# A change to a kernel

A Trainium2 kernel in Tile for eight cores. Each change is traced through the code before it is run; then its result is given, and at the end why.

## The inputs

From the reference program:

~~~python
kernel_name = 'mk_flamingo_gated_d2_seqx_r8_593f73'
~~~

The reference program's inputs, by name, type and shape, before any split over the cores:

~~~text
x: bfloat16 [16, 128, 128]
ctx_1024: bfloat16 [16, 77, 128]
fside_BxS2_0: bfloat16 [16, 77]
g_xattn: bfloat16 [2]
g_ffn: bfloat16 [2]
L0_xattn_W_out: bfloat16 [128, 128]
L0_xattn_b_out: bfloat16 [128]
L0_ffn_expert_sel: bfloat16 [16, 128]
L0_ffn_keys: bfloat16 [16, 128, 32]
L0_ffn_values: bfloat16 [16, 32, 128]
L0_ffn_route_scale: bfloat16 [1]
L1_xattn_Wq: bfloat16 [128, 1024]
L1_xattn_Wk: bfloat16 [128, 1024]
L1_xattn_Wv: bfloat16 [128, 1024]
L1_xattn_Wo: bfloat16 [1024, 128]
L1_ffn_Wg: bfloat16 [8, 128]
L1_ffn_W1: bfloat16 [8, 128, 512]
L1_ffn_b1: bfloat16 [8, 512]
L1_ffn_W2: bfloat16 [8, 512, 128]
L1_ffn_b2: bfloat16 [8, 128]
~~~

## The kernel

This version passes the check below.

~~~python
import numpy as np
import concourse.bass as bass
from concourse import mybir
from concourse.libnrt import (
    PhysicalAddress,
    get_dma_mask_from_physical,
    logical_to_physical_core_id,
)
F16 = mybir.dt.float16
B16 = mybir.dt.bfloat16
F32 = mybir.dt.float32
ACT = mybir.ActivationFunctionType
ALU = mybir.AluOpType
AX = mybir.AxisListType
ENG = mybir.EngineType
NQ = 128
S2 = 77
D = 128
NB = 2
H = 16
HD = 64
E1 = 16
E2 = 8
HID = 512
CAP = 538.0
EPS = 1e-5
SHARD = ("core_a", "core_b", "hbm")
def input_shard_spec():
    return {
        "x": (SHARD, None, None),
        "ctx_1024": (SHARD, None, None),
        "fside_BxS2_0": (SHARD, None),
    }
def _behind(tc, later, earlier):
    tc.add_manual_dep(
        later.ins,
        earlier.ins.name,
        mybir.DependencyInfo(mybir.DependencyClass.NoSync, mybir.DependencyReason.DATA),
        reason="issue order",
    )
class _InOrder:
    def __init__(self, tc, eng):
        self.tc, self.eng, self.hold, self.last = tc, eng, False, None
    def __getattr__(self, name):
        f = getattr(self.eng, name)
        def call(*a, **k):
            i = f(*a, **k)
            if self.hold and self.last is not None:
                _behind(self.tc, i, self.last)
            self.last = i
            return i
        return call
def kernel(tc, ins, outs):
    nc = tc.nc
    T_ = _InOrder(tc, nc.tensor)
    mm = T_.matmul
    tr = T_.transpose
    V_ = _InOrder(tc, nc.vector)
    A_ = nc.scalar
    P_ = nc.gpsimd
    h16 = lambda a: np.ascontiguousarray(a).astype(np.float16)
    eye = np.eye(128, dtype=np.float32)
    cen = eye - 1.0 / 128
    ones = np.ones((128, 128), np.float32)
    tok = np.arange(128) % 64 * 2 + np.arange(128) // 64
    perm = (np.arange(128)[:, None] == tok[None, :]).astype(np.float32)
    cst_d = nc.inline_tensor(h16(np.concatenate([eye, cen, perm, ones], axis=1)), name="cst")
    upper = (tok[:, None] < tok[None, :]).astype(np.float32)
    hsel_np = np.zeros((128, H, S2), np.float32)
    for h in range(H):
        hsel_np[h, h, :] = -1.0
    ex_np = np.zeros((128, 4, 128), np.float32)
    for c in range(4):
        for p in range(128):
            ex_np[c * 4 + p // 32, c, p] = 1.0
    cst2_d = nc.inline_tensor(
        h16(np.concatenate([upper, ex_np.reshape(128, -1), hsel_np.reshape(128, -1)], axis=1)), name="cst2"
    )
    low_np = np.zeros((8, 8, 128), np.float32)
    for p in range(8):
        low_np[p, :p, :] = 1.0
    low_d = nc.inline_tensor(h16(low_np), name="lowranks")
    with (
        tc.sbuf_pool(name="w", bufs=1) as W,
        tc.sbuf_pool(name="h", bufs=16) as HP,
        tc.psum_pool(name="ps", bufs=2) as PS,
        tc.manual_schedule(
            engines={ENG.Activation, ENG.Pool, ENG.SP}
        ),
    ):
        def psum(shape, tag, dtype=F32):
            return PS.tile(shape, dtype, name="ps" + tag, tag=tag)
        cnt_ = [0]
        def sb(shape, dtype=F16, name=None):
            cnt_[0] += 1
            return W.tile(shape, dtype, name=name or f"t{cnt_[0]}")
        ctx = sb([S2, NB, D], B16, "ctx")
        x0r = sb([NQ, NB, D], B16, "x0r")
        x0 = sb([NQ, NB, D], B16, "x0")
        cst = sb([128, 512], F16, "cst")
        wout = sb([D, D], B16, "wout")
        gx = sb([1, 2], B16, "gx")
        gf = sb([1, 3], B16, "gf")
        bout = sb([1, D], B16, "bout")
        wq = sb([D, H * HD], B16, "wq")
        wk = sb([D, H * HD], B16, "wk")
        wv = sb([D, H * HD], B16, "wv")
        sel = sb([E1, D], B16, "sel")
        keys = sb([D, E1, 32], B16, "keys")
        vals = sb([128, 4, D], B16, "vals")
        wo = sb([128, 8, D], B16, "wo")
        cst2 = sb([128, 128 + 512 + H * S2], F16, "cst2")
        fs = sb([S2, NB], B16, "fs")
        wg = sb([E2, D], B16, "wg")
        b2 = sb([128, D], B16, "b2")
        lowm = sb([128, 128], F16, "lowm")
        w1 = sb([D, E2, HID], B16, "w1")
        w1b = sb([D, E2, HID], B16, "w1b")
        w2 = sb([128, E2, 4, D], B16, "w2")
        w1p = sb([D, E2, HID], F16, "w1p")
        nc.sync.dma_start(out=ctx[:], in_=ins["ctx_1024"].rearrange("b k d -> k b d"))
        A_.dma_start(out=cst[:], in_=cst_d[:, :])
        nc.sync.dma_start(out=x0r[:], in_=ins["x"].rearrange("b q d -> q b d"))
        A_.dma_start(out=wout[:], in_=ins["L0_xattn_W_out"][:, :])
        A_.preload_act_table_set("natural_log_exp_and_others")
        P_.dma_start(out=gx[:], in_=ins["g_xattn"][None, :])
        P_.dma_start(out=bout[:], in_=ins["L0_xattn_b_out"][None, :])
        P_.dma_start(out=gf[:, 0:2], in_=ins["g_ffn"][None, :])
        P_.dma_start(out=gf[:, 2:3], in_=ins["L0_ffn_route_scale"][None, :])
        nc.sync.dma_start(out=wq[:], in_=ins["L1_xattn_Wq"][:, :])
        nc.sync.dma_start(out=wk[:], in_=ins["L1_xattn_Wk"][:, :])
        nc.sync.dma_start(out=sel[:], in_=ins["L0_ffn_expert_sel"][:, :])
        nc.sync.dma_start(out=keys[:], in_=ins["L0_ffn_keys"].rearrange("e d h -> d e h"))
        nc.sync.dma_start(out=cst2[:], in_=cst2_d[:, :])
        nc.sync.dma_start(
            out=vals[:],
            in_=ins["L0_ffn_values"].rearrange("e h d -> (e h) d").rearrange("(c p) d -> p c d", p=128),
        )
        nc.sync.dma_start(out=wv[:], in_=ins["L1_xattn_Wv"][:, :])
        nc.sync.dma_start(out=wo[:], in_=ins["L1_xattn_Wo"].rearrange("(c p) d -> p c d", p=128))
        I, C, PM, ON = (cst[:, i * 128 : (i + 1) * 128] for i in range(4))
        U = cst2[:, 0:128]
        ex = cst2[:, 128:640].rearrange("p (c m) -> p c m", c=4)
        hsel = cst2[:, 640:].rearrange("p (h k) -> p h k", h=H)
        cnts = sb([128, E1], F16, "cnts")
        c16 = sb([NQ, NB, 128], F16, "c16")
        mycnt = sb([1, E1], F16, "mycnt")
        gath = [sb([64, 8, 2, D], B16, f"gath{b}") for b in range(NB)]
        xo = [sb([NQ, D], B16, f"xo{b}") for b in range(NB)]
        cw = sb([S2, NB, D + 1], F16, "cw")
        V = sb([S2, NB, H, HD + 1], F16, "V")
        wselp = sb([NQ, NB, 128], F16, "wselp")
        mpad = [sb([NQ, 128], F16, f"mpad{b}") for b in range(NB)]
        x3n = [sb([NQ, D], F16, f"x3n{b}") for b in range(NB)]
        epsb = sb([128, 1], F32, "epsb")
        half = sb([128, 1], F32, "half")
        z = sb([128, 512], F16, "z")
        I32 = sb([128, 128], F32, "I32")
        V_.memset(z[:], 0.0)
        V_.memset(epsb[:], EPS)
        V_.memset(half[:], -0.5)
        V_.memset(cw[:, :, D : D + 1], 1.0)
        P_.dma_start(out=fs[:], in_=ins["fside_BxS2_0"].rearrange("b k -> k b"), allow_slow_non_contiguous=True)
        P_.dma_start(out=wg[:], in_=ins["L1_ffn_Wg"][:, :])
        behind = lambda later, earlier: _behind(tc, later, earlier)
        def warm(ps, pin, n=512):
            m = min(pin.shape[-1], ps.shape[0])
            return mm(ps[0:m, 0:n], lhsT=pin[:, 0:m], rhs=z[0 : pin.shape[0], 0:n], start=True, stop=True)
        def copy(eng, dst, src):
            return A_.copy(dst, src) if eng is A_ else V_.tensor_copy(dst, src)
        def stats(xs, dst):
            st = sb([NQ, 6], F32)
            V_.bn_stats(st[:], xs)
            return V_.bn_aggr(dst, st[:])
        def rstd_act(mv, rs):
            ln = sb(list(rs.shape), F32)
            A_.activation(ln[:], mv, ACT.Ln, bias=epsb[:])
            A_.activation(rs, ln[:], ACT.Exp, scale=-0.5)
        wqT = sb([128, 8, D], F16, "wqT")
        KT = sb([128, 8, NB * S2], F16, "KT")
        G = sb([D, H, NB * S2], F16, "G")
        G4 = G[:].rearrange("p h (b k) -> p h b k", b=NB)
        ctxT = sb([D, NB, S2], F16, "ctxT")
        ctxTf = ctxT[:].rearrange("p b k -> p (b k)")
        fs32 = sb([S2, NB], F32)
        pre = {}
        def wq_mm(g, tag):
            ps = pre["wq", g] = psum([128, 4, D], tag)
            for j in range(4):
                c = g * 4 + j
                i_ = mm(ps[:, j], lhsT=wq[:, c * 128 : (c + 1) * 128], rhs=C, start=True, stop=True)
                if g == 0 and j == 0:
                    behind(i_, s_i)
        def wq_cp(g, eng):
            copy(eng, wqT[:, g * 4 : g * 4 + 4], pre["wq", g][:])
        CG = ((0, 3), (3, 3), (6, 2))
        def k_mm(i, tag):
            c0, n = CG[i]
            ps = pre["k", i] = psum([128, 3, NB * S2], tag)
            for j in range(n):
                c = c0 + j
                i_ = mm(ps[:, j], lhsT=wk[:, c * 128 : (c + 1) * 128], rhs=ctxTf, start=True, stop=True)
                if i < 2 and j == 0:
                    behind(i_, pt_i)
        def k_cp(i, eng):
            c0, n = CG[i]
            copy(eng, KT[:, c0 : c0 + n], pre["k", i][:, 0:n])
        def g_mm(par, i, tag):
            c0, n = CG[i]
            r = slice(par * 64, par * 64 + 64)
            ps = pre["g", par, i] = psum([128, 3, NB * S2], tag)
            for j in range(n):
                c = c0 + j
                i_ = mm(ps[:, j], lhsT=wqT[r, c, :], rhs=KT[r, c, :], start=True, stop=True)
                if (par, i) == (1, 0) and j == 0:
                    behind(i_, wt_i)
        def g_cp(par, i, eng):
            c0, n = CG[i]
            copy(eng, G[:].rearrange("p (c t) k -> p t c k", t=2)[:, par, c0 : c0 + n], pre["g", par, i][:, 0:n])
        def v_mm(b, g, tag):
            ps = psum([S2, 512], tag)
            ps = pre["v", b, g] = ps[:].rearrange("p (h d) -> p h d", d=HD)
            i_ = mm(ps[:].rearrange("p h d -> p (h d)"), lhsT=ctxT[:, b], rhs=wv[:, g * 512 : (g + 1) * 512], start=True, stop=True)
        def v_cp(b, g):
            A_.activation(V[:, b, g * 8 : g * 8 + 8, 0:HD], pre["v", b, g][:], ACT.Copy, scale=fs32[:, b : b + 1])
        P_.memset(wselp[:], 0.0)
        P_.memset(V[:, :, :, HD : HD + 1], 1.0)
        for b in range(NB):
            P_.memset(mpad[b][:], 0.0)
            P_.memset(x3n[b][:, 0:1], 1.0)
        P_.tensor_copy(fs32[:], fs[:])
        for t in (cnts, lowm, b2):
            P_.memset(t[:], 0.0)
        for b in range(NB):
            P_.memset(gath[b][:], 0.0)
        P_.memset(c16[:], 0.0)
        for i in range(6):
            warm(psum([128, 512], "O"), z[:, 0:128])
        ct_ps = psum([D, NB, S2], "A")
        for b in range(NB):
            mm(ct_ps[:, b], lhsT=ctx[:, b, :], rhs=I[0:S2, 0:S2], start=True, stop=True)
        V_.tensor_copy(ctxT[:], ct_ps[:])
        x0T = sb([128, NB, 128], F16, "x0T")
        xt_ps = psum([128, NB, 128], "T")
        for b in range(NB):
            mm(xt_ps[:, b], lhsT=x0r[:, b], rhs=PM, start=True, stop=True)
        xp_ps = psum([NQ, NB, D], "B")
        for b in range(NB):
            mm(xp_ps[:, b], lhsT=PM, rhs=x0r[:, b], start=True, stop=True)
        A_.copy(x0T[:], xt_ps[:])
        ccT = sb([D, NB, S2], F16, "ccT")
        cc_ps = psum([D, NB, S2], "A")
        mm(cc_ps[:], lhsT=C, rhs=ctxT[:], start=True, stop=True)
        A_.copy(ccT[:], cc_ps[:])
        woutT = sb([D, D], F16, "woutT")
        wt_ps = psum([D, 512], "B")
        for b in range(NB):
            warm(wt_ps, x0T[:, b], 256)
        wt_ps = wt_ps[:, 0:D]
        mm(wt_ps[:], lhsT=wout[:], rhs=I, start=True, stop=True)
        mv0 = sb([NQ, NB, 2], F32)
        rs0 = sb([NQ, NB], F32)
        for b in range(NB):
            st_last = stats(xp_ps[:, b], mv0[:, b])
        s_ps = psum([NQ, NB, S2], "T")
        for b in range(NB):
            s_i = mm(s_ps[:, b], lhsT=x0T[:, b], rhs=ccT[:, b], start=True, stop=True)
        gx_ps = psum([128, 2], "O")
        mm(gx_ps[:], lhsT=ON[0:1, :], rhs=gx[:], start=True, stop=True)
        ge = sb([128, 2], F32)
        A_.activation(ge[:], gx_ps[:], ACT.Exp, scale=2.0)
        rstd_act(mv0[:, :, 1], rs0[:])
        A_.copy(woutT[:], wt_ps[:])
        gxt = sb([128, 2], F32)
        V_.tensor_scalar(out=ge[:], in0=ge[:], scalar1=1.0, scalar2=None, op0=ALU.add)
        V_.reciprocal(gxt[:], ge[:])
        V_.tensor_scalar(out=gxt[:], in0=gxt[:], scalar1=-2.0, scalar2=1.0, op0=ALU.mult, op1=ALU.add)
        mx = sb([NQ, NB], F32)
        i_ = V_.tensor_reduce(out=mx[:], in_=s_ps[:], axis=AX.X, op=ALU.max)
        behind(i_, st_last)
        rss = sb([NQ, NB], F32)
        V_.tensor_scalar(out=rss[:], in0=rs0[:], scalar1=D ** -0.5, scalar2=None, op0=ALU.mult)
        nb = sb([NQ, NB], F32)
        V_.scalar_tensor_tensor(out=nb[:], in0=mx[:], scalar=-1.0, in1=rss[:], op0=ALU.mult, op1=ALU.mult)
        p0 = sb([NQ, NB, S2], F16)
        for b in range(NB):
            A_.activation(p0[:, b], s_ps[:, b], ACT.Exp, bias=nb[:, b : b + 1], scale=rss[:, b : b + 1])
        GX0, GX1 = gxt[:, 0:1], gxt[:, 1:2]
        cw_ps = psum([S2, NB, D], "A")
        for b in range(NB):
            mm(cw_ps[:, b], lhsT=ctxT[:, b], rhs=woutT[:], start=True, stop=False)
            mm(cw_ps[:, b], lhsT=ON[0:1, 0:S2], rhs=bout[:], start=False, stop=True)
        A_.activation(cw[:, :, 0:D], cw_ps[:], ACT.Copy, scale=GX0[0:S2])
        A_.copy(x0[:], xp_ps[:])
        wq_mm(0, "O")
        wq_cp(0, A_)
        wq_mm(1, "O")
        wq_cp(1, A_)
        pt_ps = psum([S2, NB, NQ], "T", F16)
        for b in range(NB):
            pt_i = tr(pt_ps[:, b], p0[:, b], I)
        pT = sb([S2, NB, NQ], F16)
        V_.tensor_copy(pT[:], pt_ps[:])
        selT = sb([D, 2, E1], F16)
        sl_ps = psum([D, E1], "B")
        mm(sl_ps[:], lhsT=sel[:], rhs=I[0:E1, 0:E1], start=True, stop=True)
        V_.tensor_copy(selT[:, 0], sl_ps[:])
        V_.tensor_scalar(out=selT[:, 1], in0=sl_ps[:], scalar1=-1.0, scalar2=None, op0=ALU.mult)
        selC = sb([D, 2, E1], F16)
        sc_ps = psum([D, 2, E1], "A")
        mm(sc_ps[:], lhsT=C, rhs=selT[:], start=True, stop=True)
        o_ps = psum([NQ, 512], "T")
        for b in range(NB):
            warm(o_ps, p0[:, b], 512)
        o_ps = o_ps[:, 0 : NB * (D + 1)].rearrange("p (b d) -> p b d", b=NB)
        for b in range(NB):
            mm(o_ps[:, b], lhsT=pT[:, b], rhs=cw[:, b], start=True, stop=True)
        rc = sb([NQ, NB], F32)
        V_.reciprocal(rc[:], o_ps[:, :, D])
        x1b = sb([NQ, NB, D], F16, "x1b")
        x1 = sb([NQ, NB, D], F32, "x1")
        def x1_out(dst, b):
            return V_.scalar_tensor_tensor(
                out=dst[:, b], in0=o_ps[:, b, 0:D], scalar=rc[:, b : b + 1], in1=x0[:, b], op0=ALU.mult, op1=ALU.add
            )
        for b in range(NB):
            x1_out(x1b, b)
        x1t_ps = psum([128, NB, 128], "T", F16)
        wf = psum([128, 512], "O")
        for b in range(NB):
            tr(x1t_ps[:, b], x1b[:, b], I)
            warm(wf, x1b[:, b])
        warm(psum([128, 512], "O"), x1b[:, 1])
        A_.copy(selC[:], sc_ps[:])
        k_mm(0, "A")
        k_cp(0, A_)
        k_mm(1, "B")
        gf_ps = psum([128, 3], "A")
        mm(gf_ps[:], lhsT=ON[0:1, :], rhs=gf[:], start=True, stop=True)
        gft = sb([128, 3], F32)
        ge2 = sb([128, 2], F32)
        keyC = sb([D, 512], F16)
        kc_ps = psum([D, 512], "O")
        mm(kc_ps[:], lhsT=C, rhs=keys[:].rearrange("p e h -> p (e h)"), start=True, stop=True)
        x1T = sb([128, NB, 128], F16, "x1T")
        A_.copy(x1T[:], x1t_ps[:])
        mv1 = sb([NQ, NB, 2], F32)
        rs1 = sb([NQ, NB], F32)
        for b in range(NB):
            st_last = stats(x1b[:, b], mv1[:, b])
        lg_ps = psum([NQ, 512], "B")
        lg_ps = lg_ps[:, 0 : NB * 2 * E1].rearrange("p (b t e) -> p b t e", b=NB, t=2)
        for b in range(NB):
            mm(lg_ps[:, b], lhsT=x1T[:, b], rhs=selC[:], start=True, stop=True)
        k_mm(2, "A")
        g_mm(0, 0, "A")
        rstd_act(mv1[:, :, 1], rs1[:])
        pe = sb([NQ, NB, E1], F32)
        top = sb([NQ, NB, 8], F32)
        for b in range(NB):
            A_.activation(pe[:, b], lg_ps[:, b, 1], ACT.Exp, scale=rs1[:, b : b + 1])
        for b in range(NB):
            V_.max(top[:, b], lg_ps[:, b, 0])
        for b in range(NB):
            behind(x1_out(x1, b), st_last)
        A_.copy(keyC[:], kc_ps[:])
        A_.activation(ge2[:], gf_ps[:, 0:2], ACT.Exp, scale=2.0)
        k_cp(1, A_)
        k_cp(2, A_)
        hr_i = [None]
        hr = [sb([128, 4, NQ], F16) for b in range(NB)]
        def hr_mm(b):
            ps = psum([128, 512], "O")
            if b == 0:
                warm(ps, x1T[:, 0])
                warm(ps, x1T[:, 1])
            else:
                behind(warm(ps, wselp[:, 0], 256), wt_i)
            ps = ps[:].rearrange("p (c q) -> p c q", c=4)
            for c in range(4):
                i_ = mm(ps[:, c], lhsT=keyC[:, c * 128 : (c + 1) * 128], rhs=x1T[:, b], start=True, stop=True)
                if b == 1 and c == 0:
                    behind(i_, wt_i)
            hr_i[0] = i_
            A_.activation(hr[b][:], ps[:], ACT.Relu)
        hr_mm(0)
        g_cp(0, 0, A_)
        V_.tensor_scalar(out=pe[:], in0=pe[:], scalar1=1.0, scalar2=None, op0=ALU.add)
        pr = sb([NQ, NB, E1], F32)
        V_.reciprocal(pr[:], pe[:])
        for b in range(NB):
            V_.scalar_tensor_tensor(
                out=wselp[:, b, 0:E1], in0=lg_ps[:, b, 0], scalar=top[:, b, 3:4], in1=pr[:, b], op0=ALU.is_ge, op1=ALU.mult
            )
        wt_ps2 = psum([128, NB, NQ], "T", F16)
        for b in range(NB):
            wt_i = tr(wt_ps2[:, b], wselp[:, b], I)
        hr_mm(1)
        wselT = sb([128, NB, NQ], F16)
        V_.tensor_scalar(out=ge2[:], in0=ge2[:], scalar1=1.0, scalar2=None, op0=ALU.add)
        V_.reciprocal(gft[:, 0:2], ge2[:])
        V_.tensor_scalar(out=gft[:, 0:2], in0=gft[:, 0:2], scalar1=-2.0, scalar2=1.0, op0=ALU.mult, op1=ALU.add)
        V_.tensor_tensor(out=gft[:, 2:3], in0=gf_ps[:, 2:3], in1=gft[:, 0:1], op=ALU.mult)
        GF1, RG = gft[:, 1:2], gft[:, 2:3]
        sm = sb([NQ, NB], F32)
        V_.tensor_copy(wselT[:], wt_ps2[:])
        V_.tensor_reduce(out=sm[:], in_=wselp[:, :, 0:E1], axis=AX.X, op=ALU.add)
        V_.tensor_scalar(out=sm[:], in0=sm[:], scalar1=1e-9, scalar2=None, op0=ALU.max)
        rsm = sb([NQ, NB], F32)
        V_.reciprocal(rsm[:], sm[:])
        fsc = sb([NQ, NB], F32)
        V_.scalar_tensor_tensor(out=fsc[:], in0=rsm[:], scalar=RG, in1=rs1[:], op0=ALU.mult, op1=ALU.mult)
        hw = [sb([128, 4, NQ], F16) for b in range(NB)]
        ex_i = [None]
        for b in range(NB):
            ps = psum([128, 512], "O")
            ps = ps[:].rearrange("p (c q) -> p c q", c=4)
            for c in range(4):
                i_ = mm(ps[:, c], lhsT=ex[:, c, :], rhs=wselT[:, b], start=True, stop=True)
                if b == 0:
                    ex_i[0] = i_
            V_.tensor_tensor(out=hw[b][:], in0=ps[:], in1=hr[b][:], op=ALU.mult)
        x2b = sb([NQ, NB, D], F16, "x2b")
        x2 = sb([NQ, NB, D], F32, "x2")
        mv2 = sb([NQ, NB, 2], F32)
        rs2 = sb([NQ, NB], F32)
        f_ps = [None, None]
        val_i = [None]
        def x2_out(dst, b):
            return V_.scalar_tensor_tensor(
                out=dst[:, b], in0=f_ps[b][:], scalar=fsc[:, b : b + 1], in1=x1[:, b], op0=ALU.mult, op1=ALU.add
            )
        def ffn0_values(b):
            f_ps[b] = psum([NQ, D], "T")
            for c in range(4):
                val_i[0] = mm(f_ps[b][:], lhsT=hw[b][:, c], rhs=vals[:, c, :], start=(c == 0), stop=(c == 3))
        wgf = sb([D, E2], F32)
        wgT = sb([D, E2], F16)
        ps = psum([D, E2], "B")
        mm(ps[:], lhsT=wg[:], rhs=I[0:E2, 0:E2], start=True, stop=True)
        V_.tensor_copy(wgT[:], ps[:])
        ps = psum([D, E2], "B")
        mm(ps[:], lhsT=C, rhs=wgT[:], start=True, stop=True)
        V_.tensor_copy(wgf[:], ps[:])
        x2T = [sb([128, 128]) for b in range(NB)]
        x2n = [sb([NQ, D]) for b in range(NB)]
        x2nT = [sb([128, 128]) for b in range(NB)]
        mTp = [sb([128, NQ]) for b in range(NB)]
        mh = [sb([NQ, H], F32) for b in range(NB)]
        PT = [sb([S2, H, NQ]) for b in range(NB)]
        cx = [sb([NQ, H, HD]) for b in range(NB)]
        rd = [sb([NQ, H], F32) for b in range(NB)]
        cxT = [sb([128, 8, NQ]) for b in range(NB)]
        x3 = [sb([NQ, D], F32) for b in range(NB)]
        def transp(dst, src, eng, tag="T"):
            ps = psum([128, NQ], tag, F16)
            return tr(ps[:], src, I), copy(eng, dst, ps[:])
        SG = ((0, 6), (6, 6), (12, 4))
        s_t = {}
        sm_i = {}
        def smax_mm(b, i, tag="A"):
            h0, n = SG[i]
            ps = psum([NQ, 512], tag)
            pins = {}
            if (b, i) in pins:
                warm(ps, z[:, 0:128], pins[b, i])
            ps = ps[:, 0 : 6 * S2].rearrange("p (h k) -> p h k", k=S2)
            i_ = mm(ps[:, 0:n], lhsT=x2T[b][:], rhs=G4[:, h0 : h0 + n, b, :], start=True, stop=True)
            sm_i[b, i] = i_
            if (b, i) == (1, 0):
                behind(i_, st_i[0, 0])
            s_t[b, i] = ps
        def smax(b, i):
            h0, n = SG[i]
            i_ = V_.tensor_reduce(out=mh[b][:, h0 : h0 + n], in_=s_t[b, i][:, 0:n], axis=AX.X, op=ALU.max)
            if b == 1:
                behind(i_, mt_i[0][1])
        ms_i = {}
        mt_i = {}
        st_i = {}
        def mscale(b):
            ms_i[b] = V_.tensor_scalar(out=mpad[b][:, 0:H], in0=mh[b][:], scalar1=rs2[:, b : b + 1], scalar2=None, op0=ALU.mult)
        st_t = {}
        def st_g(b, g):
            ps = psum([S2, 512], "B")
            ps = st_t[b, g] = ps[:].rearrange("p (h q) -> p h q", q=NQ)
            for j in range(4):
                h = g * 4 + j
                mm(ps[:, j], lhsT=G4[:, h, b, :], rhs=x2nT[b][:], start=True, stop=False)
                st_i[b, g] = mm(ps[:, j], lhsT=hsel[:, h, :], rhs=mTp[b][:], start=False, stop=True)
        def st_exp(b, g):
            A_.activation(PT[b][:, g * 4 : g * 4 + 4], st_t[b, g][:], ACT.Exp, scale=HD ** -0.5)
        pv_t = {}
        def pv_mm(b, g):
            ps = psum([NQ, 4, HD + 1], "OT"[g % 2])
            pv_t[b, g] = ps
            for j in range(4):
                h = g * 4 + j
                mm(ps[:, j], lhsT=PT[b][:, h, :], rhs=V[:, b, h, :], start=True, stop=True)
        def pv_recip(b, g):
            V_.reciprocal(rd[b][:, g * 4 : g * 4 + 4], pv_t[b, g][:, :, HD])
        def pv_norm(b, g):
            pv_recip(b, g)
            pv_scale(b, g)
        def pv_scale(b, g):
            ps = pv_t[b, g]
            hs = slice(g * 4, g * 4 + 4)
            V_.tensor_tensor(
                out=cx[b][:, hs],
                in0=ps[:, :, 0:HD],
                in1=rd[b][:, hs].unsqueeze(2).to_broadcast([NQ, 4, HD]),
                op=ALU.mult,
            )
        def cx_tr(b, g, eng, tag="A"):
            ps = psum([128, 2, NQ], tag, F16)
            cxf = cx[b][:].rearrange("p h d -> p (h d)")
            for j in range(2):
                c = g * 2 + j
                tr(ps[:, j], cxf[:, c * 128 : (c + 1) * 128], I)
            copy(eng, cxT[b][:, g * 2 : g * 2 + 2], ps[:])
        def attn_out(b):
            ps = psum([NQ, D], "T")
            for c in range(8):
                mm(ps[:], lhsT=cxT[b][:, c, :], rhs=wo[:, c, :], start=(c == 0), stop=(c == 7))
            V_.scalar_tensor_tensor(out=x3[b][:], in0=ps[:], scalar=GX1, in1=x2[:, b], op0=ALU.mult, op1=ALU.add)
        def x2_norm(b):
            V_.tensor_scalar(
                out=x2n[b][:], in0=x2b[:, b], scalar1=mv2[:, b, 0:1], scalar2=rs2[:, b : b + 1], op0=ALU.subtract, op1=ALU.mult
            )
        g_mm(1, 0, "A")
        g_cp(1, 0, A_)
        g_mm(0, 1, "B")
        g_cp(0, 1, A_)
        g_mm(1, 1, "A")
        g_cp(1, 1, A_)
        g_mm(0, 2, "B")
        g_cp(0, 2, A_)
        g_mm(1, 2, "A")
        g_cp(1, 2, A_)
        s2 = [sb([NQ, 6], F32) for b in range(NB)]
        ffn0_values(0)
        x2_out(x2b, 0)
        T_.hold = True
        V_.hold = True
        ffn0_values(1)
        V_.bn_stats(s2[0][:], x2b[:, 0])
        transp(x2T[0][:], x2b[:, 0], A_, "B")
        x2_out(x2b, 1)
        v_mm(0, 0, "O")
        v_cp(0, 0)
        smax_mm(0, 0)
        V_.bn_aggr(mv2[:, 0], s2[0][:])
        transp(x2T[1][:], x2b[:, 1], A_, "B")
        rstd_act(mv2[:, 0:1, 1], rs2[:, 0:1])
        smax(0, 0)
        smax_mm(0, 1)
        smax(0, 1)
        v_mm(0, 1, "O")
        v_cp(0, 1)
        smax_mm(0, 2)
        x2_norm(0)
        v_mm(1, 0, "O")
        transp(x2nT[0][:], x2n[0][:], A_, "B")
        v_cp(1, 0)
        v_mm(1, 1, "O")
        v_cp(1, 1)
        smax(0, 2)
        mscale(0)
        V_.bn_stats(s2[1][:], x2b[:, 1])
        mt_i[0] = transp(mTp[0][:], mpad[0][:], V_, "B")
        V_.bn_aggr(mv2[:, 1], s2[1][:])
        rstd_act(mv2[:, 1:2, 1], rs2[:, 1:2])
        st_g(0, 0)
        st_exp(0, 0)
        x2_out(x2, 0)
        x2_out(x2, 1)
        smax_mm(1, 0)
        smax(1, 0)
        st_g(0, 1)
        st_exp(0, 1)
        x2_norm(1)
        smax_mm(1, 1)
        smax(1, 1)
        pv_mm(0, 0)
        smax_mm(1, 2)
        smax(1, 2)
        st_g(0, 2)
        ps = psum([128, NQ], "A", F16)
        tr(ps[:], x2n[1][:], I)
        st_exp(0, 2)
        A_.copy(x2nT[1][:], ps[:])
        pv_mm(0, 1)
        mscale(1)
        pv_recip(0, 0)
        st_g(0, 3)
        transp(mTp[1][:], mpad[1][:], A_, "A")
        st_exp(0, 3)
        pv_scale(0, 0)
        pv_recip(0, 1)
        pv_mm(0, 2)
        pv_scale(0, 1)
        cx_tr(0, 0, V_)
        st_g(1, 0)
        st_exp(1, 0)
        pv_recip(0, 2)
        pv_scale(0, 2)
        pv_mm(0, 3)
        cx_tr(0, 1, V_)
        pv_recip(0, 3)
        st_g(1, 1)
        st_exp(1, 1)
        pv_scale(0, 3)
        cx_tr(0, 2, V_)
        st_g(1, 2)
        st_exp(1, 2)
        cx_tr(0, 3, V_)
        pv_mm(1, 0)
        pv_recip(1, 0)
        st_g(1, 3)
        st_exp(1, 3)
        pv_mm(1, 1)
        pv_scale(1, 0)
        pv_recip(1, 1)
        pv_scale(1, 1)
        A_.preload_act_table_set("gelu_and_others")
        pid = nc.sync.partition_id()
        nc.sync.dma_start(out=lowm[0:8], in_=low_d[bass.ds(pid, 1), :, :].rearrange("a r q -> (a r) q"))
        nc.sync.dma_start(out=b2[0:E2], in_=ins["L1_ffn_b2"][:, :])
        for q in range(4):
            es = slice(q * 2, q * 2 + 2)
            nc.sync.dma_start(out=w1[:, es], in_=ins["L1_ffn_W1"][es].rearrange("e d h -> d e h"))
            nc.sync.dma_start(
                out=w1b[:, es], in_=ins["L1_ffn_W1"][es, 0:1, :].rearrange("e o h -> o e h").to_broadcast([D, 2, HID])
            )
        for q in range(2):
            es = slice(q * 4, q * 4 + 4)
            nc.sync.dma_start(out=w2[:, es], in_=ins["L1_ffn_W2"][es].rearrange("e (p c) d -> p e c d", c=4))
        P_.tensor_copy(I32[:], I)
        for e in range(E2):
            P_.tensor_tensor(out=w1p[:, e], in0=w1[:, e], in1=w1b[:, e], op=ALU.subtract)
            if e % 4 == 3:
                P_.dma_start(out=w1p[0:1, e - 3 : e + 1], in_=ins["L1_ffn_b1"][None, e - 3 : e + 1, :])
        w1v = w1p[:].rearrange("p e (m c) -> p e c m", c=4)
        mv3 = sb([NQ, NB, 2], F32)
        ve3 = sb([NQ, NB], F32)
        rs3 = sb([NQ, NB], F32)
        x3nT = [sb([128, 128]) for b in range(NB)]
        x3T = [sb([128, 128], F32) for b in range(NB)]
        vt = sb([NQ, NB, 8], F32)
        mk = sb([NQ, NB, 2, E2], F16)
        th = sb([NQ, NB, E2], F32)
        hrs = sb([NQ, NB], F32)
        mkg = sb([NQ, NB, 2, E2], F32)
        hm = sb([NQ, NB], F32)
        def ln3_stats(b):
            stats(x3[b][:], mv3[:, b])
            V_.tensor_scalar(out=ve3[:, b : b + 1], in0=mv3[:, b, 1:2], scalar1=EPS, scalar2=None, op0=ALU.add)
            P_.tensor_tensor(out=rs3[:, b : b + 1], in0=ve3[:, b : b + 1], in1=half[:], op=ALU.pow)
        def ln3_norm(b):
            V_.tensor_scalar(
                out=x3n[b][:, 1:D], in0=x3[b][:, 1:D], scalar1=mv3[:, b, 0:1], scalar2=rs3[:, b : b + 1],
                op0=ALU.subtract, op1=ALU.mult,
            )
        tr3_t = {}
        def tr3_mm(b):
            ps = tr3_t[b] = psum([128, 128], "T")
            tr(ps[:], x3[b][:], I32[:])
        def tr3_cp(b):
            V_.tensor_copy(x3T[b][:], tr3_t[b][:])
        lg = sb([NQ, NB, E2], F32)
        lg_t = {}
        def gate_mm(b):
            ps = psum([NQ, E2], "T")
            mm(ps[:], lhsT=x3T[b][:], rhs=wgf[:], start=True, stop=True)
            lg_t[b] = ps
        def gate_max(b):
            V_.max(vt[:, b], lg_t[b][:])
        def gate_mask(b):
            V_.tensor_tensor(
                out=mk[:, b],
                in0=lg_t[b][:].unsqueeze(1).to_broadcast([NQ, 2, E2]),
                in1=vt[:, b, 0:2].unsqueeze(2).to_broadcast([NQ, 2, E2]),
                op=ALU.is_equal,
            )
        def gate_pre(b):
            bs = slice(b, b + 1)
            V_.tensor_scalar(out=hrs[:, bs], in0=rs3[:, bs], scalar1=-0.5, scalar2=None, op0=ALU.mult)
            V_.tensor_scalar(out=mkg[:, b], in0=mk[:, b], scalar1=GF1, scalar2=None, op0=ALU.mult)
            V_.scalar_tensor_tensor(
                out=hm[:, bs], in0=vt[:, b, 0:1], scalar=-1.0, in1=hrs[:, bs], op0=ALU.mult, op1=ALU.mult
            )
        def gate_tanh(b):
            A_.activation(th[:, b], lg[:, b], ACT.Tanh, scale=hrs[:, b : b + 1], bias=hm[:, b : b + 1])
        hT = {}
        units = [(b, e) for b in range(NB) for e in range(E2)]
        def w1_unit(i):
            b, e = units[i]
            ps = psum([128, 4, NQ], "BA"[i % 2])
            for c in range(4):
                mm(ps[:, c], lhsT=w1v[:, e, c], rhs=x3nT[b][:], start=True, stop=True)
            hT[i] = HP.tile([128, 4, NQ], F16, name="hT", tag="hT")
            A_.activation(hT[i][:], ps[:], ACT.Gelu)
        y_ps = {}
        y_q0 = []
        def w2_unit(i):
            b, e = units[i]
            if i >= 8:
                ps = psum([NQ, D], "TBOAOTBA"[i - 8])[:]
            elif i in (0, 4, 6):
                q = y_ps["bank"] = psum([NQ, 4 if i == 0 else 2, D], "O")
                ps = q[:, 0]
                if i == 0:
                    y_q0.append(q)
            else:
                ps = y_ps["bank"][:, i if i < 4 else i % 2]
            y_ps[i] = ps
            for c in range(4):
                mm(ps, lhsT=hT[i][:, c], rhs=w2[:, e, c, :], start=(c == 0), stop=(c == 3))
        y16 = sb([NQ, 4, D])
        with tc.collective(
            replica_groups=[list(range(8))], shared_outs=[cnts[0:8], gath[0][:], gath[1][:]], sems=3
        ) as cc:
            ro = sb([NQ, NB, E2], F32)
            ee = sb([NQ, NB, E2], F32)
            es_ = sb([NQ, NB], F32)
            re = sb([NQ, NB], F32)
            eg = sb([NQ, NB, 2, E2], F32)
            def gate_soft0():
                V_.tensor_scalar(out=ee[:], in0=th[:], scalar1=1.0, scalar2=None, op0=ALU.add)
                V_.reciprocal(ro[:], ee[:])
            def gate_soft():
                V_.tensor_scalar(out=ee[:], in0=ro[:], scalar1=2.0, scalar2=-1.0, op0=ALU.mult, op1=ALU.add)
                V_.tensor_reduce(out=es_[:], in_=ee[:], axis=AX.X, op=ALU.add)
                V_.reciprocal(re[:], es_[:])
                for b in range(NB):
                    V_.scalar_tensor_tensor(
                        out=eg[:, b], in0=ee[:, b].unsqueeze(1).to_broadcast([NQ, 2, E2]), scalar=re[:, b : b + 1],
                        in1=mkg[:, b], op0=ALU.mult, op1=ALU.mult,
                    )
            V_.hold = True
            T_.hold = True
            def fill(n):
                warm(psum([128, 512], "B"), z[:, 0:128], n)
            st0 = sb([NQ, 6], F32)
            attn_out(0)
            pv_mm(1, 2)
            pv_recip(1, 2)
            V_.bn_stats(st0[:], x3[0][:])
            pv_mm(1, 3)
            cx_tr(1, 0, A_)
            cx_tr(1, 1, A_)
            V_.bn_aggr(mv3[:, 0], st0[:])
            pv_recip(1, 3)
            V_.tensor_scalar(out=ve3[:, 0:1], in0=mv3[:, 0, 1:2], scalar1=EPS, scalar2=None, op0=ALU.add)
            P_.tensor_tensor(out=rs3[:, 0:1], in0=ve3[:, 0:1], in1=half[:], op=ALU.pow)
            pv_scale(1, 2)
            fill(512)
            cx_tr(1, 2, A_, "B")
            ln3_norm(0)
            tr3_mm(0)
            pv_scale(1, 3)
            transp(x3nT[0][:], x3n[0][:], A_, "B")
            tr3_cp(0)
            cx_tr(1, 3, V_)
            w1_unit(0)
            gate_mm(0)
            gate_max(0)
            gate_mask(0)
            V_.tensor_copy(lg[:, 0], lg_t[0][:])
            attn_out(1)
            w1_unit(1)
            w1_unit(2)
            tr3_mm(1)
            st = sb([NQ, 6], F32)
            V_.bn_stats(st[:], x3[1][:])
            w1_unit(3)
            tr3_cp(1)
            V_.bn_aggr(mv3[:, 1], st[:])
            w2_unit(0)
            gate_pre(0)
            gate_tanh(0)
            V_.tensor_scalar(out=ve3[:, 1:2], in0=mv3[:, 1, 1:2], scalar1=EPS, scalar2=None, op0=ALU.add)
            P_.tensor_tensor(out=rs3[:, 1:2], in0=ve3[:, 1:2], in1=half[:], op=ALU.pow)
            gate_mm(1)
            gate_max(1)
            gate_mask(1)
            w1_unit(4)
            w2_unit(1)
            tot_ps = psum([128, E1], "T")
            for b in range(NB):
                mm(tot_ps[:], lhsT=ON, rhs=mk[:, b].rearrange("p k e -> p (k e)"), start=(b == 0), stop=(b == 1))
            V_.tensor_copy(lg[:, 1], lg_t[1][:])
            V_.tensor_copy(mycnt[:], tot_ps[0:1])
            inc = cc.remote_dma_broadcast_einops(cnts[0:8], mycnt[:], remote_sem=cc.sems[0], repeat="R p f -> S (R p) f")
            cc.wait_inc(cc.sems[0], inc, acquire=[cnts[0:8]])
            gate_pre(1)
            gate_tanh(1)
            w1_unit(5)
            ln3_norm(1)
            w2_unit(2)
            w1_unit(6)
            gate_soft0()
            transp(x3nT[1][:], x3n[1][:], V_)
            w2_unit(3)
            w1_unit(7)
            A_.copy(y16[:], y_q0[0][:])
            w2_unit(4)
            w1_unit(8)
            gate_soft()
            w2_unit(5)
            pf_ps = psum([NQ, NB, 2, E2], "T")
            for b in range(NB):
                pf = pf_ps[:, b].rearrange("p k e -> p (k e)")
                mm(pf, lhsT=U, rhs=mk[:, b].rearrange("p k e -> p (k e)"), start=True, stop=False)
                if b == 1:
                    mm(pf, lhsT=ON, rhs=mk[:, 0].rearrange("p k e -> p (k e)"), start=False, stop=False)
                mm(pf, lhsT=lowm[:], rhs=cnts[:], start=False, stop=False)
                mm(pf_ps[:, b, 1], lhsT=ON, rhs=cnts[:, 0:E2], start=False, stop=True)
            wm = sb([NQ, NB, 2, E2], F32)
            V_.scalar_tensor_tensor(
                out=wm[:].rearrange("p b k e -> p (b k e)"),
                in0=pf_ps[:].rearrange("p b k e -> p (b k e)"),
                scalar=CAP,
                in1=eg[:].rearrange("p b k e -> p (b k e)"),
                op0=ALU.is_lt,
                op1=ALU.mult,
            )
            cwt = sb([NQ, NB, E2], F32)
            V_.tensor_tensor(out=c16[:, :, 0:E2], in0=wm[:, :, 0], in1=wm[:, :, 1], op=ALU.add)
            V_.tensor_tensor(out=cwt[:], in0=wm[:, :, 0], in1=wm[:, :, 1], op=ALU.add)
            dg = sb([NQ, 4, NQ])
            cT = sb([128, NB, NQ])
            def diag(e):
                V_.tensor_scalar(out=dg[:, e], in0=I, scalar1=cwt[:, 0, e : e + 1], scalar2=None, op0=ALU.mult)
            diag(0)
            diag(1)
            sums = [[sb([NQ, D], F32) for _ in range(2)] for b in range(NB)]
            def add_y(i, dst, prev):
                b, e = units[i]
                if prev is None:
                    V_.tensor_scalar(out=dst, in0=y_ps[i], scalar1=cwt[:, b, e : e + 1], scalar2=None, op0=ALU.mult)
                    return
                V_.scalar_tensor_tensor(
                    out=dst, in0=y_ps[i], scalar=cwt[:, b, e : e + 1], in1=prev, op0=ALU.mult, op1=ALU.add
                )
            def send(b):
                for t in range(2):
                    nc.sync.dma_start(
                        out=outs[0][b].rearrange("(i t) d -> t i d", t=2)[t], in_=xo[b][64 * t : 64 * t + 64]
                    )
                for arm in tc.SwitchCoreId([ENG.Pool], n=512):
                    rank = arm.logical % 8
                    phys = _phys_of(arm, 0)
                    if rank != 0:
                        for t in range(2):
                            cc.remote_dma(
                                gath[b][:, rank, t],
                                xo[b][64 * t : 64 * t + 64],
                                remote_sem=cc.sems[1 + b],
                                pid=PhysicalAddress.from_phys(phys).pnc,
                                routing_id=arm.pa.rid,
                                dma_engine_mask=get_dma_mask_from_physical(arm.pa.phys, phys),
                            )
                    else:
                        total = 0
                        for r in range(1, 8):
                            total += 2 * bin(get_dma_mask_from_physical(_phys_of(arm, r), arm.pa.phys)).count("1")
                        cc.wait_inc(cc.sems[1 + b], total, acquire=[gath[b][:]])
                nc.sync.dma_start(
                    out=outs[0].rearrange("(r b) (i t) d -> i b r (t d)", b=NB, t=2)[:, b, 1:8],
                    in_=gath[b][:, 1:8].rearrange("i r t d -> i r (t d)"),
                )
            w1_unit(9)
            w1_unit(10)
            w2_unit(6)
            ct_ps = psum([128, NB, NQ], "T", F16)
            for b in range(NB):
                tr(ct_ps[:, b], c16[:, b], I)
            sA, sB = (t[:] for t in sums[0])
            sC, sD = (t[:] for t in sums[1])
            V_.tensor_copy(cT[:], ct_ps[:])
            w2_unit(7)
            w1_unit(11)
            w1_unit(12)
            diag(2)
            diag(3)
            acc = psum([NQ, NB, D], "T")
            for b in (1, 0):
                mm(acc[:, b], lhsT=cT[:, b], rhs=b2[:], start=True, stop=(b == 1))
            for e in range(4):
                mm(acc[:, 0], lhsT=dg[:, e], rhs=y16[:, e], start=False, stop=(e == 3))
            add_y(4, sA, x3[0][:])
            w2_unit(8)
            w1_unit(13)
            w1_unit(14)
            add_y(5, sB, None)
            add_y(6, sA, sA)
            add_y(7, sB, sB)
            V_.tensor_tensor(out=sA, in0=sA, in1=acc[:, 0], op=ALU.add)
            add_y(8, sC, x3[1][:])
            V_.tensor_tensor(out=xo[0][:], in0=sA, in1=sB, op=ALU.add)
            send(0)
            w2_unit(9)
            w1_unit(15)
            V_.tensor_tensor(out=sC, in0=sC, in1=acc[:, 1], op=ALU.add)
            add_y(9, sD, None)
            for i in range(10, 16):
                w2_unit(i)
                add_y(i, (sC, sD)[i % 2], (sC, sD)[i % 2])
            V_.tensor_tensor(out=xo[1][:], in0=sC, in1=sD, op=ALU.add)
            send(1)
def _phys_of(arm, rank):
    base = arm.logical % 128 - arm.logical % 8
    return logical_to_physical_core_id(base + rank, arm.node_id_4, trn_type="TRN2")
~~~

## The check

Each version is built for the chip and then run in the instruction-level simulator with its race detector on. The run must end, and the outputs must be finite and agree with the reference within bounds. A version can fail by a data race, a semaphore race, a deadlock, NaN or inf, wrong values, a read of memory that it has not written, or a refusal by the build. The simulator fills memory that was never written with NaN and refuses most reads of bytes that still belong to an earlier tile. Tile gives a tile its slot at its first write; tiles of one tag take their slots in the order in which the code first writes them, while other ready work may be reordered; a deadlock over slots is found when the kernel is built. The race detector takes semaphore waits and drains, with what follows from them, as order. Queue order serves between TensorE's matmuls and transposes, except in the row-tile case below; on another engine it does not order a compute instruction's write after an earlier compute instruction's read, whatever the distance. It also counts as data races, when nothing orders them, two engines on one PSUM bank and 32-partition quadrant, reads included; two matmuls from different row tiles of one tiling mode into one bank and quadrant; and two Pool instructions in which different Q7 cores both read or both write the same 16 partitions, the cores being counted from each operand's start partition. A wait on an engine's compute instruction covers its earlier compute instructions. Most reads of SBUF or PSUM bytes last written under another tensor's name are refused, padding included.

## Change 1, to the kernel above

~~~diff
--- before.py
+++ after.py
@@ -701,22 +701,17 @@
             hT[i] = HP.tile([128, 4, NQ], F16, name="hT", tag="hT")
             A_.activation(hT[i][:], ps[:], ACT.Gelu)
         y_ps = {}
-        y_q0 = []
         def w2_unit(i):
             b, e = units[i]
             if i >= 8:
                 ps = psum([NQ, D], "TBOAOTBA"[i - 8])[:]
-            elif i in (0, 4, 6):
-                q = y_ps["bank"] = psum([NQ, 4 if i == 0 else 2, D], "O")
-                ps = q[:, 0]
-                if i == 0:
-                    y_q0.append(q)
             else:
-                ps = y_ps["bank"][:, i if i < 4 else i % 2]
+                if i % 4 == 0:
+                    y_ps["bank"] = psum([NQ, 4, D], "O")
+                ps = y_ps["bank"][:, i % 4]
             y_ps[i] = ps
             for c in range(4):
                 mm(ps, lhsT=hT[i][:, c], rhs=w2[:, e, c, :], start=(c == 0), stop=(c == 3))
-        y16 = sb([NQ, 4, D])
         with tc.collective(
             replica_groups=[list(range(8))], shared_outs=[cnts[0:8], gath[0][:], gath[1][:]], sems=3
         ) as cc:
@@ -803,7 +798,6 @@
             transp(x3nT[1][:], x3n[1][:], V_)
             w2_unit(3)
             w1_unit(7)
-            A_.copy(y16[:], y_q0[0][:])
             w2_unit(4)
             w1_unit(8)
             gate_soft()
@@ -828,12 +822,8 @@
             cwt = sb([NQ, NB, E2], F32)
             V_.tensor_tensor(out=c16[:, :, 0:E2], in0=wm[:, :, 0], in1=wm[:, :, 1], op=ALU.add)
             V_.tensor_tensor(out=cwt[:], in0=wm[:, :, 0], in1=wm[:, :, 1], op=ALU.add)
-            dg = sb([NQ, 4, NQ])
             cT = sb([128, NB, NQ])
-            def diag(e):
-                V_.tensor_scalar(out=dg[:, e], in0=I, scalar1=cwt[:, 0, e : e + 1], scalar2=None, op0=ALU.mult)
-            diag(0)
-            diag(1)
+            sE = sb([NQ, D], F32)
             sums = [[sb([NQ, D], F32) for _ in range(2)] for b in range(NB)]
             def add_y(i, dst, prev):
                 b, e = units[i]
@@ -870,40 +860,42 @@
                     out=outs[0].rearrange("(r b) (i t) d -> i b r (t d)", b=NB, t=2)[:, b, 1:8],
                     in_=gath[b][:, 1:8].rearrange("i r t d -> i r (t d)"),
                 )
+            P_.tensor_scalar(out=sE[:], in0=y_ps[0], scalar1=cwt[:, 0, 0:1], scalar2=None, op0=ALU.mult)
+            for e in range(1, 4):
+                P_.scalar_tensor_tensor(
+                    out=sE[:], in0=y_ps[e], scalar=cwt[:, 0, e : e + 1], in1=sE[:], op0=ALU.mult, op1=ALU.add
+                )
             w1_unit(9)
+            w2_unit(6)
             w1_unit(10)
-            w2_unit(6)
             ct_ps = psum([128, NB, NQ], "T", F16)
             for b in range(NB):
                 tr(ct_ps[:, b], c16[:, b], I)
             sA, sB = (t[:] for t in sums[0])
             sC, sD = (t[:] for t in sums[1])
+            add_y(4, sA, x3[0][:])
             V_.tensor_copy(cT[:], ct_ps[:])
             w2_unit(7)
             w1_unit(11)
+            add_y(5, sB, None)
+            acc = psum([NQ, NB, D], "T")
+            for b in (0, 1):
+                mm(acc[:, b], lhsT=cT[:, b], rhs=b2[:], start=True, stop=True)
+            P_.tensor_tensor(out=sE[:], in0=sE[:], in1=acc[:, 0], op=ALU.add)
+            w2_unit(8)
             w1_unit(12)
-            diag(2)
-            diag(3)
-            acc = psum([NQ, NB, D], "T")
-            for b in (1, 0):
-                mm(acc[:, b], lhsT=cT[:, b], rhs=b2[:], start=True, stop=(b == 1))
-            for e in range(4):
-                mm(acc[:, 0], lhsT=dg[:, e], rhs=y16[:, e], start=False, stop=(e == 3))
-            add_y(4, sA, x3[0][:])
-            w2_unit(8)
             w1_unit(13)
-            w1_unit(14)
-            add_y(5, sB, None)
             add_y(6, sA, sA)
             add_y(7, sB, sB)
-            V_.tensor_tensor(out=sA, in0=sA, in1=acc[:, 0], op=ALU.add)
+            w2_unit(9)
+            w1_unit(14)
+            V_.tensor_tensor(out=sA, in0=sA, in1=sB, op=ALU.add)
             add_y(8, sC, x3[1][:])
-            V_.tensor_tensor(out=xo[0][:], in0=sA, in1=sB, op=ALU.add)
+            add_y(9, sD, None)
+            V_.tensor_tensor(out=xo[0][:], in0=sA, in1=sE[:], op=ALU.add)
             send(0)
-            w2_unit(9)
             w1_unit(15)
             V_.tensor_tensor(out=sC, in0=sC, in1=acc[:, 1], op=ALU.add)
-            add_y(9, sD, None)
             for i in range(10, 16):
                 w2_unit(i)
                 add_y(i, (sC, sD)[i % 2], (sC, sD)[i % 2])
~~~

### Trace

1. The hunks in order.
   - Hunk 1: `y_q0` and `y16` go. `w2_unit` for i < 8 now opens a `[NQ, 4, D]` fp32 tile of tag "O" (one 2 KiB bank) at i = 0 and i = 4, instead of at 0, 4 and 6.
   - Hunk 2: `A_.copy(y16[:], y_q0[0][:])` goes.
   - Hunk 3: `dg`, `diag`, `diag(0)` and `diag(1)` go; `sE`, `[NQ, D]` fp32 in SBUF, is new.
   - Hunk 4: four new Pool instructions form `sE` from `y_ps[0..3]`. `acc` is now two closed one-matmul groups. A new Pool `tensor_tensor` reads `acc[:, 0]`. Units and `add_y` calls are reordered, and `xo[0]` becomes `sA + sE` after `sA += sB`.

2. New operands, engine by engine. The first new Pool line is `P_.tensor_scalar(out=sE[:], in0=y_ps[0], scalar1=cwt[:, 0, 0:1], ...)`. What memory holds `y_ps[0]`? In `w2_unit(0)`, `y_ps["bank"] = psum([NQ, 4, D], "O")` and `ps = y_ps["bank"][:, i % 4]`, then `y_ps[i] = ps`. The helper is `PS.tile(shape, dtype, ...)` with `PS` from `tc.psum_pool(name="ps", bufs=2)`. So `in0` is PSUM, at columns 0..127 of the bank.

3. Is `P_` perhaps an engine that may read PSUM? `P_ = nc.gpsimd`, bound directly, with no wrapper that picks another engine. The Trainium skill's PSUM page states that GpSimd has neither a read nor a write port to PSUM, and that any GpSimd op with a PSUM operand fails the back end's verifier ("GPSIMD Instructions cannot access PSUM"). Nothing in the hunk copies the bank to SBUF first: the only such copy, `A_.copy(y16[:], y_q0[0][:])`, was removed. This operand is not legal.

4. The same test on the other Pool lines. `P_.scalar_tensor_tensor(out=sE[:], in0=y_ps[e], ...)` for e = 1, 2, 3 reads columns 128..255, 256..383 and 384..511 of the same bank: PSUM again. `P_.tensor_tensor(out=sE[:], in0=sE[:], in1=acc[:, 0], op=ALU.add)` reads `acc = psum([NQ, NB, D], "T")`: PSUM again. Five instructions break the rule.

5. Does the kernel already hand PSUM to Pool anywhere? The earlier `P_` compute lines are memsets of SBUF tiles, `P_.tensor_copy(fs32[:], fs[:])`, `P_.tensor_copy(I32[:], I)` with `I` from `cst` in SBUF, the `w1p` subtractions and the `pow` on `ve3` and `half`. All are SBUF. No line gives evidence that a PSUM operand is taken on Pool.

6. Slots of tag "O", bufs 2. Before `w2_unit(0)` the last "O" tiles are `pv_mm(1, 0)` and `pv_mm(1, 2)`, both read by `pv_recip` and `pv_scale` ahead of it. `w2_unit(0)` takes a slot and `w2_unit(4)` takes the other. The next "O" writers are units i = 10 (`"TBOAOTBA"[2]`) and i = 12 (index 4).
   - Unit 10 needs the slot of the units 0 to 3, whose last readers are the four Pool instructions. Those wait on `cwt`, which comes from `wm`; `pf_ps` and `eg` feed that, all before unit 10 in the code.
   - Unit 12 needs the slot of units 4 to 7, last read by `add_y(7, sB, sB)`, which is before `send(0)`. No cycle over "O" if the Pool reads were allowed.

7. Tag "T": `pf_ps`, `ct_ps`, `acc`, unit 8, unit 13.
   - `acc` takes the slot of `pf_ps`, read by the `wm` instruction.
   - Unit 8 takes the slot of `ct_ps`, read by `V_.tensor_copy(cT[:], ct_ps[:])`, which precedes `w2_unit(7)`.
   - Unit 13 takes the slot of unit 8, last read by `add_y(8, sC, x3[1][:])`, in code before the loop of 10 to 15. This closes.

8. Tags "B" and "A" after the reordering. `w1_unit` alternates B (even) and A (odd), each read by a Gelu. Unit 9 (`"TBOAOTBA"[1]`) takes "B" between `w1_unit(13)` and `w1_unit(14)`. V's `add_y(9, sD, None)` reads it, after `add_y(8)`.
   - With two slots, `w1_unit(14)` takes the slot of unit 12's tile, free after its Gelu. Units 11 (A), 14 (B) and 15 (A) take theirs after earlier Gelus and `add_y`s. V holds program order, and each `add_y` needs only matmuls ahead of it in T's order. This closes.

9. Does PSUM accumulation still hold? `w2_unit` groups in one bank run one after another: unit 0's four matmuls end before unit 1's first `start=True`, so clearing the bank's bits interrupts no open group. `acc[:, 0]` and `acc[:, 1]` each close with `start=True, stop=True`. The data of the other columns stays, as first_mm clears bits and not data. Closes.

10. The sum itself. `sA` holds x3[0] + y4 + y6, `sB` holds y5 + y7, and `sE` holds y0 to y3 plus the b2 term. `xo[0] = sA + sB + sE` has every term once. For b = 1, `sD` starts at `add_y(9, sD, None)` and `sC` at `add_y(8, ...)`, then `acc[:, 1]`. Values would agree.

11. Semaphores: `send` and the `cc.sems` waits are unaltered. `sE` is 512 bytes per partition against the removed `y16` and `dg` of 1024 bytes each, so SBUF use falls. No leftover name remains: `y16`, `dg`, `diag` and `y_q0` have no use left in the printed code.

12. Ranking. The slots, accumulation, arithmetic and semaphores hold. The five Pool instructions with PSUM operands are a certain fault on every schedule, and they are met while the kernel is built, before any race or value could show. The first is `P_.tensor_scalar` on `y_ps[0]`. The forecast is a refusal by the build over GpSimd reading PSUM.

Verdict before the run: the build refuses it (chance of passing: 2 in 100).

### Result

The version was refused by the build.

~~~text
ValueError: I-943 (InstTensorScalarPtr): ins[0], tensor 'psO_831', is in PSUM, which the Pool engine (nc.gpsimd) cannot read or write, and the compiler refuses it. Issue this instruction on nc.vector or nc.scalar, or give it a tensor in SBUF
~~~

## Why change 1 failed

Another version passed the same check. Against the failing version:

~~~diff
--- before.py
+++ after.py
@@ -691,6 +691,7 @@
             )
         def gate_tanh(b):
             A_.activation(th[:, b], lg[:, b], ACT.Tanh, scale=hrs[:, b : b + 1], bias=hm[:, b : b + 1])
+        y16 = sb([NQ, 2, D])
         hT = {}
         units = [(b, e) for b in range(NB) for e in range(E2)]
         def w1_unit(i):
@@ -798,6 +799,7 @@
             transp(x3nT[1][:], x3n[1][:], V_)
             w2_unit(3)
             w1_unit(7)
+            A_.copy(y16[:], y_ps["bank"][:, 0:2])
             w2_unit(4)
             w1_unit(8)
             gate_soft()
@@ -860,11 +862,10 @@
                     out=outs[0].rearrange("(r b) (i t) d -> i b r (t d)", b=NB, t=2)[:, b, 1:8],
                     in_=gath[b][:, 1:8].rearrange("i r t d -> i r (t d)"),
                 )
-            P_.tensor_scalar(out=sE[:], in0=y_ps[0], scalar1=cwt[:, 0, 0:1], scalar2=None, op0=ALU.mult)
-            for e in range(1, 4):
-                P_.scalar_tensor_tensor(
-                    out=sE[:], in0=y_ps[e], scalar=cwt[:, 0, e : e + 1], in1=sE[:], op0=ALU.mult, op1=ALU.add
-                )
+            sF = sb([NQ, D], F32)
+            P_.tensor_scalar(out=sE[:], in0=y16[:, 0], scalar1=cwt[:, 0, 0:1], scalar2=None, op0=ALU.mult)
+            P_.tensor_scalar(out=sF[:], in0=y16[:, 1], scalar1=cwt[:, 0, 1:2], scalar2=None, op0=ALU.mult)
+            P_.tensor_tensor(out=sE[:], in0=sE[:], in1=sF[:], op=ALU.add)
             w1_unit(9)
             w2_unit(6)
             w1_unit(10)
@@ -873,26 +874,27 @@
                 tr(ct_ps[:, b], c16[:, b], I)
             sA, sB = (t[:] for t in sums[0])
             sC, sD = (t[:] for t in sums[1])
-            add_y(4, sA, x3[0][:])
+            add_y(2, sA, x3[0][:])
             V_.tensor_copy(cT[:], ct_ps[:])
+            add_y(3, sA, sA)
+            add_y(4, sB, sE[:])
             w2_unit(7)
             w1_unit(11)
-            add_y(5, sB, None)
+            add_y(5, sA, sA)
             acc = psum([NQ, NB, D], "T")
             for b in (0, 1):
                 mm(acc[:, b], lhsT=cT[:, b], rhs=b2[:], start=True, stop=True)
-            P_.tensor_tensor(out=sE[:], in0=sE[:], in1=acc[:, 0], op=ALU.add)
             w2_unit(8)
             w1_unit(12)
             w1_unit(13)
-            add_y(6, sA, sA)
-            add_y(7, sB, sB)
+            add_y(6, sB, sB)
+            add_y(7, sA, sA)
+            V_.tensor_tensor(out=sB, in0=sB, in1=acc[:, 0], op=ALU.add)
+            add_y(8, sC, x3[1][:])
             w2_unit(9)
             w1_unit(14)
-            V_.tensor_tensor(out=sA, in0=sA, in1=sB, op=ALU.add)
-            add_y(8, sC, x3[1][:])
+            V_.tensor_tensor(out=xo[0][:], in0=sA, in1=sB, op=ALU.add)
             add_y(9, sD, None)
-            V_.tensor_tensor(out=xo[0][:], in0=sA, in1=sE[:], op=ALU.add)
             send(0)
             w1_unit(15)
             V_.tensor_tensor(out=sC, in0=sC, in1=acc[:, 1], op=ALU.add)
~~~

The change hands PSUM operands to the Pool engine. `w2_unit(0)` writes into `psum([NQ, 4, D], "O")`, and `y_ps[0]` is a slice of that bank. The new line `P_.tensor_scalar(out=sE[:], in0=y_ps[0], scalar1=cwt[:, 0, 0:1], ...)` runs on `P_ = nc.gpsimd`. It is the first of the new Pool lines, and it fits I-943: `ins[0]` is `psO_831`, a tile of tag "O". The deciding rule is in the message and, in agreement, in the Trainium skill's PSUM page: GpSimd has no PSUM port.

Four more instructions share the fault: `P_.scalar_tensor_tensor` with `in0=y_ps[e]` for e = 1 to 3, and `P_.tensor_tensor` with `in1=acc[:, 0]`. The message names only the first.

The repair cures it. `A_.copy(y16[:], y_ps["bank"][:, 0:2])` brings y0 and y1 to SBUF on ScalarE, and Pool now reads `y16[:, 0]` and `y16[:, 1]`. `add_y(2, sA, x3[0][:])` and `add_y(3, sA, sA)` read y2 and y3 on Vector, and `V_.tensor_tensor(out=sB, in0=sB, in1=acc[:, 0], op=ALU.add)` reads `acc[:, 0]` there. In the first passing kernel the `y_q0` bank was emptied by `A_.copy`, and `acc` was read on Vector.

On a chip. The build refuses this version, so no program exists and nothing reaches a chip.

The trace in hindsight. The deciding step is step 3: it follows `y_ps[0]` from `PS.tile` to `P_` and applies the GpSimd rule. Step 4 counts five offending instructions; 1 + 3 + 1 agrees. The slot walks in steps 6 to 8 match `"TBOAOTBA"`, `"BA"[i % 2]` and two slots per tag, and step 10 counts each term once. Those steps remain not run for this version, since the build stopped first, so the result settles only the engine question.

To carry over. When a change moves part of an accumulation onto `nc.gpsimd` to relieve Vector, trace every input operand back to its pool, through aliases such as `y_ps[e]` and `acc[:, 0]`. Any that comes from a PSUM pool must first be copied to SBUF by ScalarE or VectorE, or be read there.
